# A change to a kernel

A Trainium2 kernel in raw Bass. Each change is traced through the code before it is run; then its result is given, and at the end why.

## The inputs

The reference program's inputs, by name, type and shape:

~~~text
x: float32 [128, 32, 512]
cond_128: float32 [128, 128]
L0_cond_W0: float32 [128, 128]
L0_cond_b0: float32 [128]
L0_cond_W1: float32 [128, 128]
L0_cond_b1: float32 [128]
L0_cond_W2: float32 [128, 8]
L0_cond_b2: float32 [8]
L0_cond_weight: float32 [8, 32, 32, 1]
L0_cond_bias_k: float32 [8, 32]
L0_ffn_W_base: float32 [512, 512]
L0_ffn_b_base: float32 [512]
L0_ffn_A_w: float32 [16, 512]
L0_ffn_B_w: float32 [512, 16]
L0_ffn_router_w: float32 [8, 512]
L0_ffn_cores: float32 [8, 16, 16]
~~~

## The kernel

This version passes the check below. Lines that stand in the diff are not repeated here, as marked.

~~~python
from contextlib import ExitStack
import concourse.bass as bass
from concourse import mybir
F32 = mybir.dt.float32
F32R = mybir.dt.float32r
ALU = mybir.AluOpType
ACT = mybir.ActivationFunctionType
# ... lines 8 to 14 stand in the diff
    KC = W2.shape[1]
    O = W_base.shape[0]
    E, R, _ = cores.shape
    SPT = P // CH
    TILES = BATCH * CH // P
    GROUPS = TILES // GROUP
    DC = D // P
    OH = O // 2
# ... lines 23 to 31 stand in the diff
    NBIAS = 5
    x_t = x.rearrange("(g j s) c d -> g j (s c) d", j=GROUP, s=SPT)
    out_t = out.rearrange("(g j s) c d -> g j (s c) d", j=GROUP, s=SPT)
    with ExitStack() as ctx:
        def sb(name, shape, dt=F32):
            return ctx.enter_context(nc.sbuf_tensor(name, shape, dt))
        def ps(name, shape):
            return ctx.enter_context(nc.psum_tensor(name, shape, F32))
        def sem(name):
            return ctx.enter_context(nc.semaphore(name))
        ident = sb("ident", [P, P])
        one = sb("one", [P, 1])
        gelu_one = sb("gelu_one", [P, 1])
        cond_sb = sb("cond_sb", [P, P])
        condT = sb("condT", [P, P])
        W0_sb = sb("W0_sb", [P, P])
        W1_sb = sb("W1_sb", [P, P])
        W2_sb = sb("W2_sb", [P, KC])
        b0_col = sb("b0_col", [P, 1])
        b1_col = sb("b1_col", [P, 1])
        b2_bc = sb("b2_bc", [P, KC])
        h1T = sb("h1T", [P, P])
        h2T = sb("h2T", [P, P])
        clog = sb("clog", [P, KC])
        cnmax = sb("cnmax", [P, 1])
# ... lines 57 to 73 stand in the diff
        bias_rows = sb("bias_rows", [P, TILES * P])
        Wb_sb = sb("Wb_sb", [P, O // P, D])
        ar_sb = sb("ar_sb", [SM, D])
        Bw_sb = sb("Bw_sb", [P, O // P, R])
        bb_row = sb("bb_row", [1, O])
        cores_sb = sb("cores_sb", [P, R])
# ... lines 80 to 91 stand in the diff
        tail_w = sb("tail_w", [P, O], F32R)
        x_sb = sb("x_sb", [P, GROUP, D])
        yT_h = sb("yT_h", [P, YBUFS, DC, P], F32R)
        yT_l = sb("yT_l", [P, YBUFS, DC, P], F32R)
        small = sb("small", [P, SM])
        nmax = sb("nmax", [P, 1])
        eprob = sb("eprob", [P, E])
        esum = sb("esum", [P, 1])
        rinv = sb("rinv", [P, 1])
        z = sb("z", [P, E, R])
        zT_h = sb("zT_h", [P, P], F32R)
        zT_l = sb("zT_l", [P, P], F32R)
        tail_s = sb("tail_s", [P, 2, P], F32R)
        out_sb = sb("out_sb", [P, GROUP, O])
        pm = [ps("pm0", [P, 2, 512]), ps("pm1", [P, 2, 512])]
# ... lines 107 to 118 stand in the diff
            return (px if last_tile(g, j) else pz)[:, 0:P]
        def pmT(g, j):
            return (px if last_tile(g, j) else pz)[0:BIAS, P:2 * P]
        def yT_bank(g, j):
            return pq[:, 1] if is_tile(g, j, 1) else px[:]
        ld_cond, ld_w0, ld_w1, ld_w2 = sem("ld_cond"), sem("ld_w0"), sem("ld_w1"), sem("ld_w2")
        ld_b0, ld_b1, ld_b2, ld_kw, ld_kb = sem("ld_b0"), sem("ld_b1"), sem("ld_b2"), sem("ld_kw"), sem("ld_kb")
        ld_ar, ld_bw, ld_bb = sem("ld_ar"), sem("ld_bw"), sem("ld_bb")
        ld_wb = [sem(f"ld_wb{k}") for k in range(DC)]
        ld_cores = sem("ld_cores")
# ... lines 129 to 134 stand in the diff
        ident_ok, tail_s_set = sem("ident_ok"), sem("tail_s_set")
# ... lines 136 to 151 stand in the diff
        core_h_ok, core_l_ok = sem("core_h_ok"), sem("core_l_ok")
        yT_ps, yT_h_ok = sem("yT_ps"), sem("yT_h_ok")
        yT_l_ok, y0_l_ok = sem("yT_l_ok"), sem("y0_l_ok")
        u_ps = sem("u_ps")
        small_ok, nmax_ok, eprob_ok, rinv_ok, z_ok = (
            sem("small_ok"), sem("nmax_ok"), sem("eprob_ok"), sem("rinv_ok"), sem("z_ok"))
        zT_ps, zT_h_ok, zT_l_ok = sem("zT_ps"), sem("zT_h_ok"), sem("zT_l_ok")
        mT_ps, mT_h_ok, mT_l_ok = sem("mT_ps"), sem("mT_h_ok"), sem("mT_l_ok")
# ... lines 160 to 165 stand in the diff
        def nth_of_parity(g, j):
            return g * (GROUP // 2) + j // 2
        def wait_past(eng, semaphore, n):
            if not (isinstance(n, int) and n <= 0):
                eng.wait_ge(semaphore, n)
        def back(g, j, n):
            return (g, j - n) if j >= n else (g - 1, j - n + GROUP)
        def ahead(g, j, n):
            return (g, j + n) if j + n < GROUP else (g + 1, j + n - GROUP)
        def real(g, j):
            return not isinstance(g, int) or 0 <= tile_of(g, j) < TILES
        def is_tile(g, j, t):
            return isinstance(g, int) and tile_of(g, j) == t
        def first(g, j):
            return is_tile(g, j, 0)
        def last_tile(g, j):
            return is_tile(g, j, TILES - 1)
        def run(eng, step, closing=None):
            for j in range(GROUP):
                step(0, j)
            with eng.Fori(1, GROUPS - 1) as g:
                for j in range(GROUP):
                    step(g, j)
            for j in range(GROUP - 2 if closing else GROUP):
                step(GROUPS - 1, j)
            if closing:
# ... lines 192 to 246 stand in the diff
                    for h in range(2):
                        cols = slice(h * OH, (h + 1) * OH)
                        sp.wait_ge(final_ok[j % 2], n + h + 1)
                        sp.dma_start(out_t[g, j][:, cols], out_sb[:, j, cols]).then_inc(stored[j], 16)
                else:
                    sp.wait_ge(final_ok[j % 2], n + 1)
                    sp.dma_start(out_t[g, j], out_sb[:, j, :]).then_inc(stored[j], 16)
            def step(g, j):
                if real(g, j):
                    store(g, j)
                    if real(g + 1, j):
                        sp.wait_ge(yT_ps, tile_of(g, j) + 1)
                        load_x(g + 1, j)
            run(sp, step)
            for j in range(GROUP):
                sp.wait_ge(stored[j], 16 * (GROUPS + (1 if j == GROUP - 1 else 0)))
        @block.gpsimd
        def _(pool):
            pool.memset(ident[:], 0.0).then_inc(ident_ok, 1)
            pool.wait_ge(ident_ok, 1)
            pool.affine_select(out=ident[:], in_=ident[:], compare_op=ALU.not_equal, fill=1.0, base=0,
                               pattern=[[-1, P]], channel_multiplier=1).then_inc(ident_ok, 1)
            pool.dma_start(b0_col[:], b0.unsqueeze(1)).then_inc(ld_b0, 16)
# ... lines 270 to 277 stand in the diff
            pool.dma_start(Bw_sb[:], B_w.rearrange("(c p) r -> p c r", p=P)).then_inc(ld_bw, 16)
            pool.dma_start(bb_row[:], b_base.unsqueeze(0)).then_inc(ld_bb, 16)
            pool.dma_start(cores_sb[:], cores.rearrange("e r q -> (e r) q")).then_inc(ld_cores, 16)
            pool.wait_ge(ablk_zero_p, 1)
            pool.memset(core_h[:].bitcast(F32), 0.0)
            pool.memset(core_l[:].bitcast(F32), 0.0)
            pool.memset(tail_w[:].bitcast(F32), 0.0).then_inc(zeros_set, 1)
            pool.wait_ge(zeros_set, 1)
            pool.memset(tail_s[BIAS:P].bitcast(F32), 1.0).then_inc(tail_s_set, 1)
            pool.wait_ge(tail_s_set, 1)
            pool.wait_ge(ld_bb, 16)
            pool.tensor_copy(bb_hl[0:1, 0, :], bb_row[:]).then_inc(bb_h_ok, 1)
            pool.wait_ge(bb_h_ok, 1)
# ... lines 291 to 296 stand in the diff
                par = j % 2
                wait_past(pool, brow_ok, m)
                wait_past(pool, tail_ps[par], 2 * nth_of_parity(g, j))
                pool.tensor_copy(tail_s[BIAS:BIAS + 3, par, :],
                                 bias_rows[BIAS:BIAS + 3, bass.ds(m * P, P)]).then_inc(brow_ok, 1)
            for j in range(GROUP):
                bias_rows_of(0, j)
            with pool.Fori(1, GROUPS) as g:
                for j in range(GROUP):
                    bias_rows_of(g, j)
        @block.tensor
        def _(pe):
            def mix(g, j):
                t = tile_of(g, j)
# ... lines 311 to 316 stand in the diff
                                     start=True, stop=True)
                last.then_inc(yT_ps, 1)
            def product(g, j, half, k0=0, k1=DC):
                par = j % 2
                if half == 0 and not last_tile(g, j):
                    wait_past(pe, final_ok[par], nth_of_parity(g, j))
# ... lines 323 to 329 stand in the diff
                                         start=(k == 0 and n == 0), stop=(k == DC - 1 and n == 2))
                if half == 0:
                    last.then_inc(u_ps, 1)
            def z_transpose(g, j):
                m = tile_of(g, j)
                pe.wait_ge(z_ok, m + 1)
                pe.transpose(pzT(g, j), z[:].rearrange("p e r -> p (e r)"), ident[:]).then_inc(zT_ps, 1)
            def core_product(g, j):
                pe.wait_ge(zT_l_ok, tile_of(g, j) + 1)
                for n, (s, w) in enumerate(((core_h, zT_h), (core_h, zT_l), (core_l, zT_h))):
                    last = pe.matmul(pmT(g, j), s[:], w[:], start=(n == 0), stop=(n == 2))
                last.then_inc(mT_ps, 1)
            def tail(g, j):
                m = tile_of(g, j)
                par = j % 2
                pe.wait_ge(mT_l_ok, m + 1)
                for half in range(2):
                    pe.matmul(pm_of(g, j)[:, half, 0:OH], tail_s[:, par, :],
                              tail_w[:, half * OH:(half + 1) * OH],
                              start=False, stop=True, skip_group_check=True).then_inc(tail_ps[par], 1)
            def keep_busy(n, bank=pq[:, 0]):
                for _ in range(n):
                    pe.transpose(bank[:, 0:P], ident[:], ident[:])
            def transposes_w(k):
                pe.wait_ge(ld_wb[k], 16)
                for c in range(O // P):
# ... lines 356 to 361 stand in the diff
            pe.transpose(pz[:, 0:P], cond_sb[:], ident[:]).then_inc(condT_ps, 1)
            keep_busy(WARM["condT"])
            pe.wait_ge(ld_w0, 16)
            pe.wait_ge(condT_ok, 1)
            pe.matmul(pz[:, P:2 * P], W0_sb[:], condT[:], start=True, stop=True).then_inc(h1_ps, 1)
            keep_busy(WARM["h1"])
# ... lines 368 to 436 stand in the diff
                    pe.wait_ge(bwT_l_ok, 1)
                product(g, j, 1, 0, 1)
                if real(*r):
                    tail(*r)
                product(g, j, 1, 1, DC)
                if first(g, j):
                    pe.wait_ge(aggb_col_ok, SPT)
                z_transpose(g, j)
            def closing(y, a, b):
                product(*a, 0)
                core_product(*y)
                product(*b, 0)
                tail(*y)
                z_transpose(*a)
                product(*a, 1)
                core_product(*a)
                z_transpose(*b)
                product(*b, 1, 0, DC // 2)
                tail(*a)
                core_product(*b)
                product(*b, 1, DC // 2, DC)
                tail(*b)
            run(pe, step, closing)
        @block.scalar
        def _(act):
            def high_yT(g, j):
                act.wait_ge(yT_ps, tile_of(g, j) + 1)
                act.activation(yT_h[:, j % YBUFS].rearrange("p c t -> p (c t)"), yT_bank(g, j),
                               ACT.Copy).then_inc(yT_h_ok, 1)
            def exps(g, j):
                act.wait_ge(nmax_ok, tile_of(g, j) + 1)
                act.activation(eprob[:], small[:, R:SM], ACT.Exp, bias=nmax[:, 0:1],
                               accum_out=esum[:, 0:1]).then_inc(eprob_ok, 1)
            def high_zT(g, j):
                act.wait_ge(zT_ps, tile_of(g, j) + 1)
                act.activation(zT_h[:], pzT(g, j), ACT.Copy).then_inc(zT_h_ok, 1)
            def high_mT(g, j):
                act.wait_ge(mT_ps, tile_of(g, j) + 1)
                wait_past(act, tail_ps[j % 2], 2 * nth_of_parity(g, j))
                act.activation(tail_s[0:BIAS, j % 2, :], pmT(g, j), ACT.Copy).then_inc(mT_h_ok, 1)
            def high_w(k):
# ... lines 478 to 491 stand in the diff
            act.wait_ge(h1_ps, 1)
            act.activation(h1T[:], pz[:, P:2 * P], ACT.Gelu, bias=b0_col[:, 0:1]).then_inc(h1_ok, 1)
            act.wait_ge(ld_b1, 16)
            act.wait_ge(h2_ps, 1)
# ... lines 496 to 523 stand in the diff
                for row in (HIGH, MIDDLE):
                    act.activation(tail_w[row:row + R, :], bwT, ACT.Copy,
                                   scale=SCALING).then_inc(bwT_h_ok, 1)
# ... lines 527 to 544 stand in the diff
                exps(*a)
                high_zT(*a)
                exps(*b)
                high_mT(*a)
                high_zT(*b)
                high_mT(*b)
            run(act, step, closing)
        @block.vector
        def _(dve):
            def low(out_, whole, high):
                return dve.tensor_tensor(out_, whole, high.bitcast(F32), ALU.subtract)
            def low_yT(g, j):
                dve.wait_ge(yT_h_ok, tile_of(g, j) + 1)
                low(yT_l[:, j % YBUFS].rearrange("p c t -> p (c t)"), yT_bank(g, j),
                    yT_h[:, j % YBUFS].rearrange("p c t -> p (c t)")).then_inc(yT_l_ok, 1)
            def small_columns(g, j):
                m = tile_of(g, j)
                wait_past(dve, z_ok, m)
                dve.wait_ge(u_ps, m + 1)
                dve.scalar_tensor_tensor(out=small[:], in0=wsum_s[:], scalar=aggb_col[:, bass.ds(m, 1)],
                                         in1=pm_of(g, j)[:, 0, OH:OH + SM],
                                         op0=ALU.mult, op1=ALU.add).then_inc(small_ok, 1)
                dve.wait_ge(small_ok, m + 1)
                dve.tensor_reduce(nmax[:], small[:, R:SM], AX_X, ALU.max, negate=True).then_inc(nmax_ok, 1)
            def routed(g, j):
                m = tile_of(g, j)
                dve.wait_ge(eprob_ok, m + 1)
                dve.reciprocal(rinv[:], esum[:]).then_inc(rinv_ok, 1)
                wait_past(dve, zT_ps, m)
                dve.wait_ge(rinv_ok, m + 1)
                dve.scalar_tensor_tensor(out=z[:], in0=small[:, 0:R].unsqueeze(1).to_broadcast([P, E, R]),
                                         scalar=rinv[:, 0:1], in1=eprob[:].unsqueeze(2).to_broadcast([P, E, R]),
                                         op0=ALU.mult, op1=ALU.mult).then_inc(z_ok, 1)
            def low_zT(g, j):
                dve.wait_ge(zT_h_ok, tile_of(g, j) + 1)
                low(zT_l[:], pzT(g, j), zT_h[:]).then_inc(zT_l_ok, 1)
            def low_mT(g, j):
                dve.wait_ge(brow_ok, tile_of(g, j) + 1)
                dve.wait_ge(mT_h_ok, tile_of(g, j) + 1)
                low(tail_s[MIDDLE:MIDDLE + R, j % 2, :], pmT(g, j)[MIDDLE:MIDDLE + R, :],
                    tail_s[MIDDLE:MIDDLE + R, j % 2, :]).then_inc(mT_l_ok, 1)
            def final(g, j):
                par = j % 2
                n = nth_of_parity(g, j)
                wait_past(dve, stored[j], 16 * g)
                if last_tile(g, j):
                    for h in range(2):
                        cols = slice(h * OH, (h + 1) * OH)
                        dve.wait_ge(tail_ps[par], 2 * n + h + 1)
                        dve.tensor_tensor(out_sb[:, j, cols], pm_of(g, j)[:, h, 0:OH], x_sb[:, j, cols],
                                          ALU.add).then_inc(final_ok[par], 1)
                else:
                    dve.wait_ge(tail_ps[par], 2 * (n + 1))
                    dve.tensor_tensor(out_sb[:, j, :].rearrange("p (h o) -> p h o", h=2), pm_of(g, j)[:, :, 0:OH],
# ... lines 599 to 677 stand in the diff
                                         in1=tail_w[HIGH:HIGH + R, :].bitcast(F32),
                                         op0=ALU.mult, op1=ALU.subtract).then_inc(bwT_l_ok, 1)
                dve.wait_ge(core_h_ok, 1)
                low(core_l[:, 0:R], cores_sb[:], core_h[:, 0:R])
# ... lines 682 to 687 stand in the diff
                    low_zT(*r)
# ... lines 689 to 703 stand in the diff
                low_mT(*y)
                routed(*a)
                small_columns(*b)
                low_zT(*a)
                routed(*b)
                final(*y)
                low_mT(*a)
                low_zT(*b)
                final(*a)
                low_mT(*b)
                final(*b)
            run(dve, step, closing)
_INS = ['x', 'cond_128', 'L0_cond_W0', 'L0_cond_b0', 'L0_cond_W1', 'L0_cond_b1', 'L0_cond_W2', 'L0_cond_b2',
        'L0_cond_weight', 'L0_cond_bias_k', 'L0_ffn_W_base', 'L0_ffn_b_base', 'L0_ffn_A_w', 'L0_ffn_B_w',
        'L0_ffn_router_w', 'L0_ffn_cores']
def kernel(**inputs):
    import numpy as _np
    import concourse.bacc as _bacc
    from concourse import mybir as _mybir
    from concourse.bass_utils import run_bass_kernel_spmd as _run
    nc = _bacc.Bacc("TRN2", target_bir_lowering=False, num_devices=1)
    arrays, args = {}, []
    for name in _INS:
        a = _np.ascontiguousarray(inputs[name])
        arrays[f"in_{name}_dram"] = a
        args.append(nc.dram_tensor(f"in_{name}_dram", a.shape, _mybir.dt.from_np(a.dtype), kind="ExternalInput").ap())
    out = nc.dram_tensor("out_0_dram", inputs['x'].shape, _mybir.dt.float32, kind="ExternalOutput").ap()
    adaln_ffn(nc, *args, out)
    r = _run(nc, [arrays], core_ids=[0])
    return r.results[0]["out_0_dram"]
~~~

## The check

Each version is built for the chip and then run in the instruction-level simulator with its race detector on. The run must end, and the outputs must be finite and agree with the reference within bounds. A version can fail by a data race, a semaphore race, a deadlock, NaN or inf, wrong values, a read of memory that it has not written, or a refusal by the build. The simulator fills memory that was never written with NaN and refuses most reads of bytes that still belong to an earlier tile.

## Change 1, to the kernel above

~~~diff
--- before.py
+++ after.py
@@ -8,7 +8,7 @@
 AX_X = mybir.AxisListType.X
 P = 128
 GROUP = 8
-WARM = {"start": 9, "condT": 3, "h1": 2, "h2": 4, "clog": 9, "agg2": 4, "agg3": 4}
+WARM = {"start": 9, "condT": 3, "h1": 2, "A": 8}
 def adaln_ffn(nc, x, cond, W0, b0, W1, b1, W2, b2, weight, bias_k, W_base, b_base, A_w, B_w,
               router_w, cores, out):
     BATCH, CH, D = x.shape
@@ -23,9 +23,7 @@
     SM = R + E
     COLS = (OH + SM, OH)
     SCALING = 2.0
-    KW, KB = KC * CH * CH // P, KC * CH // P
-    AC = 8
-    STACK = 3 * KC
+    NEAR = 2
     assert E * R == P and O % 2 == 0 and D % P == 0 and TILES % GROUP == 0 and BATCH == P
     HIGH, MIDDLE, LOW, BIAS = 0, 32, 64, 96
     YBUFS = 4
@@ -57,17 +55,11 @@
         cexp = sb("cexp", [P, KC])
         csum = sb("csum", [P, 1])
         crinv = sb("crinv", [P, 1])
-        att = sb("att", [P, KC])
-        att_h = sb("att_h", [P, KC], F32R)
-        att3 = sb("att3", [P, 3, KC])
-        attS = sb("attS", [STACK, P], F32R)
-        kw = sb("kw", [P, KW])
-        kw_h = sb("kw_h", [P, KW], F32R)
-        kw_l = sb("kw_l", [P, KW], F32R)
-        kb = sb("kb", [P, KB])
-        kb_h = sb("kb_h", [P, KB], F32R)
-        kb_l = sb("kb_l", [P, KB], F32R)
-        kwS = sb("kwS", [STACK, CH + 1, CH], F32R)
+        attT = sb("attT", [KC, P])
+        kw8 = sb("kw8", [KC, CH * CH])
+        kb8 = sb("kb8", [KC, CH])
+        agg_sb = sb("agg_sb", [P, CH, CH])
+        aggb_sb = sb("aggb_sb", [P, CH])
         ablk = sb("ablk", [P, TILES, SPT, CH])
         aggb_hl = sb("aggb_hl", [P, 2, CH], F32R)
         aggb_col = sb("aggb_col", [P, TILES])
@@ -80,12 +72,8 @@
         WT_h = sb("WT_h", [P, DC, 2, COLS[0]], F32R)
         WT_l = sb("WT_l", [P, DC, 2, COLS[0]], F32R)
         wsum_s = sb("wsum_s", [P, SM])
-        wsum_parts = sb("wsum_parts", [P, O // P, DC])
-        scrap = sb("scrap", [P, O // P, P])
-        scrap_ar = sb("scrap_ar", [SM, D])
-        wsum_col = sb("wsum_col", [P, O // P])
-        wsum_a = sb("wsum_a", [SM, 1])
-        wsum_hl = sb("wsum_hl", [O // P, 2, P], F32R)
+        ones_r = sb("ones_r", [P, P], F32R)
+        wsum_hl = sb("wsum_hl", [1, 2, O], F32R)
         bb_hl = sb("bb_hl", [1, 2, O], F32R)
         core_h = sb("core_h", [P, BIAS], F32R)
         core_l = sb("core_l", [P, BIAS], F32R)
@@ -107,12 +95,12 @@
         pq = ps("pq", [P, 2, 512])
         px = ps("px", [P, 512])
         pz = ps("pz", [P, 512])
-        agg_banks = [pq[:], pm[1][:], pm[0][:], pq[:]]
         w_banks = [pm[0][:, 0], pm[0][:, 1], pm[1][:, 0], pm[1][:, 1]]
-        arT = pz[:, P:P + DC * SM]
-        bwT = pm[1][0:R, 1]
-        wsumT = pm[1][0:O // P, 0, 0:P]
-        wsum_bc = pz[:, 0:SM]
+        arT = px[:, 0:DC * SM]
+        aggb_ps_tile = pz[:, 2 * P:2 * P + CH]
+        aggbT = pz[0:CH, 3 * P:4 * P]
+        bwT = pq[0:R, 0]
+        wsum = pm[1]
         def pm_of(g, j):
             return pq if last_tile(g, j) else pm[j % 2]
         def pzT(g, j):
@@ -129,6 +117,8 @@
         ld_x = [sem(f"ld_x{j}") for j in range(GROUP)]
         stored = [sem(f"stored{j}") for j in range(GROUP)]
         rows_back = sem("rows_back")
+        a_tile = [sem(f"a_tile{t}") for t in range(NEAR)]
+        a_near, a_far, aggd_in = sem("a_near"), sem("a_far"), sem("aggd_in")
         tail_rows = sem("tail_rows")
         one_set, zeros_set, ablk_zero_d, ablk_zero_p = (
             sem("one_set"), sem("zeros_set"), sem("ablk_zero_d"), sem("ablk_zero_p"))
@@ -136,16 +126,14 @@
         condT_ps, condT_ok = sem("condT_ps"), sem("condT_ok")
         h1_ps, h1_ok, h2_ps, h2_ok = sem("h1_ps"), sem("h1_ok"), sem("h2_ps"), sem("h2_ok")
         clog_ps, clog_ok, cnmax_ok, cexp_ok = sem("clog_ps"), sem("clog_ok"), sem("cnmax_ok"), sem("cexp_ok")
-        crinv_ok, att_ok, att3_ok, attT_ps, attS_ok = (
-            sem("crinv_ok"), sem("att_ok"), sem("att3_ok"), sem("attT_ps"), sem("attS_ok"))
-        kw_h_ok, kw_l_ok, kwS_back = sem("kw_h_ok"), sem("kw_l_ok"), sem("kwS_back")
-        kb_h_ok, kb_l_ok, kbS_back = sem("kb_h_ok"), sem("kb_l_ok"), sem("kbS_back")
-        aggw_ps, ablk_a, ablk_d = sem("aggw_ps"), sem("ablk_a"), sem("ablk_d")
-        aggb_ps, aggb_hl_ok, aggb_col_ok = sem("aggb_ps"), sem("aggb_hl_ok"), sem("aggb_col_ok")
+        crinv_ok, attT_ps, attT_ok = sem("crinv_ok"), sem("attT_ps"), sem("attT_ok")
+        agg_ps, agg_a, agg_d = sem("agg_ps"), sem("agg_a"), sem("agg_d")
+        aggb_ps, aggb_ok, aggbT_ps = sem("aggb_ps"), sem("aggb_ok"), sem("aggbT_ps")
+        aggb_hl_ok, aggb_col_ok = sem("aggb_hl_ok"), sem("aggb_col_ok")
         arT_ps, arT_h_ok, arT_l_ok = sem("arT_ps"), sem("arT_h_ok"), sem("arT_l_ok")
+        w0_h_ok = sem("w0_h_ok")
         wT_ps, wT_h_ok, wT_l_ok = sem("wT_ps"), sem("wT_h_ok"), sem("wT_l_ok")
-        wsum_parts_ok, wsum_last_ok, wsum_a_ok, wsum_col_ok, wsum_ps = (
-            sem("wsum_parts_ok"), sem("wsum_last_ok"), sem("wsum_a_ok"), sem("wsum_col_ok"), sem("wsum_ps"))
+        ones_set, wsum_ps = sem("ones_set"), sem("wsum_ps")
         wsum_h_ok, wsum_l_ok, wsum_s_ok = sem("wsum_h_ok"), sem("wsum_l_ok"), sem("wsum_s_ok")
         bb_h_ok, bb_l_ok = sem("bb_h_ok"), sem("bb_l_ok")
         bwT_ps, bwT_h_ok, bwT_l_ok = sem("bwT_ps"), sem("bwT_h_ok"), sem("bwT_l_ok")
@@ -160,6 +148,7 @@
         brow_ok = sem("brow_ok")
         tail_ps = [sem("tail_ps0"), sem("tail_ps1")]
         final_ok = [sem("final_ok0"), sem("final_ok1")]
+        aggd = nc.dram_tensor("aggd", (P, CH, CH), F32).ap()
         block = ctx.enter_context(nc.Block())
         def tile_of(g, j):
             return g * GROUP + j
@@ -192,55 +181,47 @@
                 closing(*((GROUPS - 1, GROUP - n) for n in (3, 2, 1)))
         @block.sync
         def _(sp):
-            def load_wb(k):
-                sp.dma_start(Wb_sb[:, :, k * P:(k + 1) * P],
-                             W_base[:, k * P:(k + 1) * P].rearrange("(c p) d -> p c d", p=P)).then_inc(ld_wb[k], 16)
-            def stack_kw(n, part):
-                sp.dma_start(kwS[n * KC:(n + 1) * KC, 0:CH, :].bitcast(F32),
-                             part[:].bitcast(F32)).then_inc(kwS_back, 16)
-            def stack_kb(n, part):
-                sp.dma_start(kwS[n * KC:(n + 1) * KC, CH, :].bitcast(F32),
-                             part[:].bitcast(F32)).then_inc(kbS_back, 16)
+            def place(t):
+                for q in range(SPT):
+                    b = t * SPT + q
+                    sp.dma_start(ablk[q * CH:(q + 1) * CH, t, q, :], agg_sb[b:b + 1, :, :]).then_inc(a_tile[t], 16)
+            def place_many(t0, t1, done):
+                for q in range(SPT):
+                    sp.dma_start(ablk[q * CH:(q + 1) * CH, t0:t1, q, :],
+                                 aggd.rearrange("(t s) i o -> s i t o", s=SPT)[q, :, t0:t1, :]).then_inc(done, 16)
             def load_x(g, j):
                 sp.dma_start(x_sb[:, j, :], x_t[g, j]).then_inc(ld_x[j], 16)
             sp.dma_start(cond_sb[:], cond).then_inc(ld_cond, 16)
             sp.dma_start(W0_sb[:], W0).then_inc(ld_w0, 16)
-            sp.dma_start(kw[:], weight.rearrange("k (h o) i one -> (k h) (o i one)", h=P // KC)).then_inc(ld_kw, 16)
             sp.dma_start(W1_sb[:], W1).then_inc(ld_w1, 16)
-            load_wb(0)
-            sp.wait_ge(kw_h_ok, 1)
-            stack_kw(0, kw_h)
-            stack_kw(1, kw_h)
-            sp.wait_ge(kw_l_ok, 1)
-            stack_kw(2, kw_l)
-            load_wb(1)
-            load_wb(2)
-            load_wb(3)
-            load_x(0, 0)
-            load_x(0, 1)
-            sp.wait_ge(kb_h_ok, 1)
-            stack_kb(0, kb_h)
-            stack_kb(1, kb_h)
-            sp.wait_ge(kb_l_ok, 1)
-            stack_kb(2, kb_l)
-            load_x(0, 2)
-            load_x(0, 3)
+            sp.dma_start(kw8[:], weight.rearrange("k o i one -> k (o i one)")).then_inc(ld_kw, 16)
+            for j in range(4):
+                load_x(0, j)
+            sp.wait_ge(ablk_zero_d, 1)
+            sp.wait_ge(agg_d, 1)
+            sp.wait_ge(agg_a, 1)
+            for t in range(NEAR):
+                place(t)
+            sp.dma_start(aggd, agg_sb[:]).then_inc(aggd_in, 16)
             sp.wait_ge(aggb_hl_ok, 2)
             for r, part in enumerate((0, 1, 0)):
                 sp.dma_start(bias_rows[BIAS + r:BIAS + r + 1, :],
                              aggb_hl[:, part, :].bitcast(F32)).then_inc(rows_back, 16)
+            sp.wait_ge(aggd_in, 16)
+            place_many(NEAR, GROUP, a_near)
             sp.wait_ge(zeros_set, 1)
             sp.wait_ge(bb_l_ok, 1)
             sp.dma_start(tail_w[BIAS + 3:BIAS + NBIAS, :].bitcast(F32),
                          bb_hl[:].rearrange("p r o -> p (r o)").bitcast(F32)).then_inc(tail_rows, 16)
-            load_x(0, 4)
             sp.wait_ge(wsum_h_ok, 1)
             sp.wait_ge(wsum_l_ok, 1)
             for r, part in enumerate((0, 0, 1)):
                 sp.dma_start(tail_w[BIAS + r:BIAS + r + 1, :].bitcast(F32),
                              wsum_hl[:, part, :].bitcast(F32)).then_inc(tail_rows, 16)
-            for j in range(5, GROUP):
+            for j in range(4, GROUP):
                 load_x(0, j)
+            sp.wait_ge(ablk_zero_p, 1)
+            place_many(GROUP, TILES, a_far)
             def store(g, j):
                 n = nth_of_parity(g, j)
                 if last_tile(g, j):
@@ -270,8 +251,9 @@
             pool.dma_start(b1_col[:], b1.unsqueeze(1)).then_inc(ld_b1, 16)
             pool.dma_start(W2_sb[:], W2).then_inc(ld_w2, 16)
             pool.dma_start(b2_bc[:], b2.unsqueeze(0).to_broadcast([P, KC])).then_inc(ld_b2, 16)
-            pool.dma_start(kb[:], bias_k.rearrange("k (h o) -> (k h) o", h=P // KC)).then_inc(ld_kb, 16)
+            pool.dma_start(kb8[:], bias_k).then_inc(ld_kb, 16)
             pool.wait_ge(ident_ok, 2)
+            pool.memset(ones_r[:].bitcast(F32), 1.0).then_inc(ones_set, 1)
             pool.memset(ablk[:, TILES // 2:TILES], 0.0).then_inc(ablk_zero_p, 1)
             pool.dma_start(ar_sb[0:R, :], A_w).then_inc(ld_ar, 16)
             pool.dma_start(ar_sb[R:SM, :], router_w).then_inc(ld_ar, 16)
@@ -291,6 +273,11 @@
             pool.tensor_tensor(bb_hl[0:1, 1, :], bb_row[:], bb_hl[0:1, 0, :].bitcast(F32),
                                ALU.subtract).then_inc(bb_l_ok, 1)
             pool.wait_ge(bb_l_ok, 1)
+            pool.wait_ge(aggb_ok, 1)
+            pool.tensor_copy(aggb_hl[:, 0, :], aggb_sb[:]).then_inc(aggb_hl_ok, 1)
+            pool.wait_ge(aggb_hl_ok, 1)
+            pool.tensor_tensor(aggb_hl[:, 1, :], aggb_sb[:], aggb_hl[:, 0, :].bitcast(F32),
+                               ALU.subtract).then_inc(aggb_hl_ok, 1)
             pool.wait_ge(rows_back, 16 * 3)
             def bias_rows_of(g, j):
                 m = tile_of(g, j)
@@ -311,6 +298,12 @@
                 pe.wait_ge(ld_x[j], 16 * (g + 1))
                 if not is_tile(g, j, 1):
                     wait_past(pe, yT_l_ok, t - 1)
+                if isinstance(g, int) and t < NEAR:
+                    pe.wait_ge(a_tile[t], 16 * SPT)
+                if is_tile(g, j, NEAR):
+                    pe.wait_ge(a_near, 16 * SPT)
+                if is_tile(g, j, GROUP):
+                    pe.wait_ge(a_far, 16 * SPT)
                 moving = ablk[:, bass.ds(t, 1), :, :].rearrange("p t s o -> p (t s o)")
                 for k in range(DC):
                     last = pe.matmul(yT_bank(g, j)[:, k * P:(k + 1) * P], x_sb[:, j, k * P:(k + 1) * P], moving,
@@ -323,7 +316,6 @@
                 for k in range(k0, k1):
                     if first(g, j) and half == 0:
                         pe.wait_ge(y0_l_ok, k // (DC // 2) + 1)
-                        pe.wait_ge(wT_l_ok, k + 1)
                     for n, (s, w) in enumerate(((yT_h, WT_h), (yT_h, WT_l), (yT_l, WT_h))):
                         last = pe.matmul(pm_of(g, j)[:, half, 0:COLS[half]], s[:, j % YBUFS, k, :],
                                          w[:, k, half, 0:COLS[half]],
@@ -356,6 +348,19 @@
                     last = pe.transpose(w_banks[k][:, c * P:(c + 1) * P],
                                         Wb_sb[:, c, k * P:(k + 1) * P], ident[:])
                 last.then_inc(wT_ps, 1)
+            def transposes_bw():
+                pe.wait_ge(ld_bw, 16)
+                for c in range(O // P):
+                    last = pe.transpose(bwT[:, c * P:(c + 1) * P], Bw_sb[:, c, :], ident[:])
+                last.then_inc(bwT_ps, 1)
+            def column_sums():
+                pe.wait_ge(ones_set, 1)
+                for half in range(2):
+                    for k in range(DC):
+                        for n, w in enumerate((WT_h, WT_l)):
+                            last = pe.matmul(wsum[:, half, 0:COLS[half]], ones_r[:], w[:, k, half, 0:COLS[half]],
+                                             start=(k == 0 and n == 0), stop=(k == DC - 1 and n == 1))
+                last.then_inc(wsum_ps, 1)
             pe.wait_ge(ident_ok, 2)
             keep_busy(WARM["start"])
             pe.wait_ge(ld_cond, 16)
@@ -368,69 +373,48 @@
             pe.wait_ge(ld_w1, 16)
             pe.wait_ge(h1_ok, 1)
             pe.matmul(pz[:, 0:P], W1_sb[:], h1T[:], start=True, stop=True).then_inc(h2_ps, 1)
-            keep_busy(WARM["h2"])
+            transposes_w(0)
             pe.wait_ge(ld_w2, 16)
             pe.wait_ge(h2_ok, 1)
             pe.matmul(pz[:, P:P + KC], h2T[:], W2_sb[:], start=True, stop=True).then_inc(clog_ps, 1)
-            transposes_w(0)
-            keep_busy(WARM["clog"])
-            pe.wait_ge(att3_ok, 2)
-            pe.transpose(pz[0:STACK, 0:P], att3[:].rearrange("p n k -> p (n k)"), ident[:]).then_inc(attT_ps, 1)
             transposes_w(1)
-            pe.wait_ge(kwS_back, 16 * 3)
-            pe.wait_ge(attS_ok, 1)
-            for n, banks in enumerate(agg_banks):
-                if n == 2:
-                    keep_busy(WARM["agg2"], px)
-                    pe.wait_ge(wT_l_ok, 2)
-                if n == 3:
-                    keep_busy(WARM["agg3"], px)
-                    pe.wait_ge(ablk_a, 1)
-                for c in range(AC):
-                    last = pe.matmul(banks[0:CH, c // 4, (c % 4) * P:(c % 4 + 1) * P], kwS[:, n * AC + c, :], attS[:],
-                                     start=True, stop=True)
-                last.then_inc(aggw_ps, 1)
-            pe.wait_ge(ablk_d, 1)
             transposes_w(2)
+            pe.wait_ge(cexp_ok, 1)
+            pe.transpose(pz[0:KC, 0:P], cexp[:], ident[:]).then_inc(attT_ps, 1)
             transposes_w(3)
+            pe.wait_ge(ld_kw, 16)
+            pe.wait_ge(attT_ok, 1)
+            for h in range(2):
+                pe.matmul(pq[:, h], attT[:], kw8[:, h * 512:(h + 1) * 512], start=True, stop=True).then_inc(agg_ps, 1)
+            pe.wait_ge(ld_kb, 16)
+            pe.matmul(aggb_ps_tile, attT[:], kb8[:], start=True, stop=True).then_inc(aggb_ps, 1)
             pe.wait_ge(ld_ar, 32)
             for k in range(DC):
                 last = pe.transpose(arT[:, k * SM:(k + 1) * SM], ar_sb[:, k * P:(k + 1) * P], ident[0:SM, 0:SM])
             last.then_inc(arT_ps, 1)
-            pe.wait_ge(ablk_a, 3)
-            pe.wait_ge(ablk_d, 2)
+            pe.wait_ge(aggb_ok, 1)
+            pe.transpose(aggbT, aggb_sb[:], ident[:]).then_inc(aggbT_ps, 1)
+            pe.wait_ge(agg_d, 1)
+            transposes_bw()
+            pe.wait_ge(wT_l_ok, DC)
+            pe.wait_ge(arT_l_ok, 1)
+            column_sums()
+            keep_busy(WARM["A"], pm[0][:, 0])
             mix(0, 0)
+            pe.wait_ge(agg_a, 1)
             mix(0, 1)
-            pe.wait_ge(arT_l_ok, 1)
-            pe.wait_ge(kbS_back, 16 * 3)
-            pe.matmul(pz[:, 2 * P:2 * P + CH], attS[:], kwS[:, CH, :], start=True, stop=True)
-            pe.matmul(pz[0:CH, 3 * P:4 * P], kwS[:, CH, :], attS[:], start=True, stop=True)
-            pe.wait_ge(wsum_a_ok, 1)
-            pe.matmul(wsum_bc, wsum_a[:].to_broadcast([SM, P]), ident[0:SM, 0:SM],
-                      start=True, stop=True).then_inc(aggb_ps, 1)
-            def transposes_bw():
-                pe.wait_ge(ld_bw, 16)
-                for c in range(O // P):
-                    last = pe.transpose(bwT[:, c * P:(c + 1) * P], Bw_sb[:, c, :], ident[:])
-                last.then_inc(bwT_ps, 1)
-            def column_sums():
-                pe.wait_ge(wsum_col_ok, 1)
-                pe.transpose(wsumT, wsum_col[:], ident[:]).then_inc(wsum_ps, 1)
             def step(g, j):
                 r = back(g, j, 1)
                 if first(*r):
+                    pe.wait_ge(wsum_s_ok, 1)
                     pe.wait_ge(wsum_l_ok, 1)
                     pe.wait_ge(yT_l_ok, 1)
                 product(g, j, 0)
-                if first(g, j):
-                    transposes_bw()
                 if first(*r):
                     pe.wait_ge(core_l_ok, 1)
                 if real(*r):
                     core_product(*r)
                 mix(*ahead(g, j, 2))
-                if first(g, j):
-                    column_sums()
                 if first(*r):
                     pe.wait_ge(tail_rows, 64)
                 if first(*r):
@@ -478,14 +462,9 @@
                 act.wait_ge(wT_ps, k + 1)
                 act.activation(WT_h[:, k, :, 0:OH], w_banks[k].rearrange("p (h o) -> p h o", h=2),
                                ACT.Copy).then_inc(wT_h_ok, 1)
-            def block_diagonal(n, b0=0, b1=2):
-                act.wait_ge(aggw_ps, n + 1)
-                c0, c1 = n * AC + b0 * AC // 2, n * AC + b1 * AC // 2
-                from_ps = agg_banks[n][0:CH, b0:b1].rearrange("p b (c t s) -> p t (b c) s", c=AC // 2, s=SPT)
-                for s in range(SPT):
-                    last = act.activation(ablk[s * CH:(s + 1) * CH, :, s, c0:c1], from_ps[:, :, :, s],
-                                          ACT.Copy)
-                last.then_inc(ablk_a, 1)
+            for k in range(DC):
+                act.dma_start(Wb_sb[:, :, k * P:(k + 1) * P],
+                              W_base[:, k * P:(k + 1) * P].rearrange("(c p) d -> p c d", p=P)).then_inc(ld_wb[k], 16)
             act.wait_ge(one_set, 1)
             act.activation(gelu_one[:], one[:], ACT.Gelu)
             act.wait_ge(ld_b0, 16)
@@ -496,28 +475,17 @@
             act.activation(h2T[:], pz[:, 0:P], ACT.Gelu, bias=b1_col[:, 0:1]).then_inc(h2_ok, 1)
             act.wait_ge(cnmax_ok, 1)
             act.activation(cexp[:], clog[:], ACT.Exp, bias=cnmax[:, 0:1], accum_out=csum[:, 0:1]).then_inc(cexp_ok, 1)
-            high_w(0)
-            act.wait_ge(attT_ps, 1)
-            act.activation(attS[:], pz[0:STACK, 0:P], ACT.Copy).then_inc(attS_ok, 1)
             high_w(1)
-            act.wait_ge(ablk_zero_d, 1)
-            act.wait_ge(ablk_zero_p, 1)
-            block_diagonal(0)
-            block_diagonal(2)
-            block_diagonal(3, 0, 1)
+            act.wait_ge(agg_ps, 2)
+            act.wait_ge(crinv_ok, 1)
+            act.activation(agg_sb[:, :, CH // 2:CH].rearrange("p i o -> p o i"),
+                           pq[:, 1].rearrange("p (o i) -> p o i", i=CH), ACT.Copy,
+                           scale=crinv[:, 0:1]).then_inc(agg_a, 1)
             high_w(2)
             high_w(3)
             act.wait_ge(arT_ps, 1)
             act.activation(WT_h[:, :, 0, OH:OH + SM], arT.rearrange("p (c s) -> p c s", c=DC),
                            ACT.Copy).then_inc(arT_h_ok, 1)
-            act.activation(scrap_ar[:], ar_sb[:], ACT.Copy,
-                           accum_out=wsum_a[:, 0:1]).then_inc(wsum_a_ok, 1)
-            high_yT(0, 0)
-            high_yT(0, 1)
-            act.wait_ge(ld_wb[DC - 1], 16)
-            for c in range(O // P):
-                act.activation(scrap[:, c, :], Wb_sb[:, c, (DC - 1) * P:DC * P], ACT.Copy,
-                               accum_out=wsum_parts[:, c, DC - 1:DC]).then_inc(wsum_last_ok, 1)
             def low_rank_weights():
                 act.wait_ge(bwT_ps, 1)
                 act.wait_ge(zeros_set, 1)
@@ -527,18 +495,19 @@
                 act.wait_ge(ld_cores, 16)
                 act.activation(core_h[:].rearrange("p (n c) -> p n c", n=3)[:, :, 0:R],
                                cores_sb[:].unsqueeze(1).to_broadcast([P, 3, R]), ACT.Copy).then_inc(core_h_ok, 1)
+            low_rank_weights()
+            act.wait_ge(wsum_ps, 1)
+            act.activation(wsum_hl[:, 0, :].rearrange("p (h o) -> p h o", h=2), wsum[0:1, :, 0:OH],
+                           ACT.Copy).then_inc(wsum_h_ok, 1)
+            high_yT(0, 0)
+            high_yT(0, 1)
             def step(g, j):
                 r = back(g, j, 1)
                 if real(*r):
                     high_zT(*r)
                     high_mT(*r)
                 exps(g, j)
-                if first(g, j):
-                    act.wait_ge(wsum_ps, 1)
-                    act.activation(wsum_hl[:, 0, :], wsumT, ACT.Copy).then_inc(wsum_h_ok, 1)
                 high_yT(*ahead(g, j, 2))
-                if first(g, j):
-                    low_rank_weights()
             def closing(y, a, b):
                 high_zT(*y)
                 high_mT(*y)
@@ -599,79 +568,45 @@
                                       x_sb[:, j, :].rearrange("p (h o) -> p h o", h=2),
                                       ALU.add).then_inc(final_ok[par], 1)
             def low_w(k):
-                dve.wait_ge(wT_h_ok, k + 1)
+                if k == 0:
+                    dve.wait_ge(w0_h_ok, 1)
+                else:
+                    dve.wait_ge(wT_h_ok, k)
                 low(WT_l[:, k, :, 0:OH], w_banks[k].rearrange("p (h o) -> p h o", h=2),
                     WT_h[:, k, :, 0:OH]).then_inc(wT_l_ok, 1)
-            def sum_w(k):
-                dve.wait_ge(ld_wb[k], 16)
-                dve.tensor_reduce(wsum_parts[:, :, k], Wb_sb[:, :, k * P:(k + 1) * P], AX_X,
-                                  ALU.add).then_inc(wsum_parts_ok, 1)
-            def block_diagonal(n, b0=0, b1=2):
-                dve.wait_ge(aggw_ps, n + 1)
-                c0, c1 = n * AC + b0 * AC // 2, n * AC + b1 * AC // 2
-                from_ps = agg_banks[n][0:CH, b0:b1].rearrange("p b (c t s) -> p t (b c) s", c=AC // 2, s=SPT)
-                for s in range(SPT):
-                    last = dve.tensor_copy(ablk[s * CH:(s + 1) * CH, :, s, c0:c1], from_ps[:, :, :, s])
-                last.then_inc(ablk_d, 1)
             dve.memset(one[:], 1.0).then_inc(one_set, 1)
             dve.memset(ablk[:, 0:TILES // 2], 0.0).then_inc(ablk_zero_d, 1)
             dve.wait_ge(condT_ps, 1)
             dve.tensor_copy(condT[:], pz[:, 0:P]).then_inc(condT_ok, 1)
-            dve.wait_ge(ld_kw, 16)
-            dve.tensor_copy(kw_h[:], kw[:]).then_inc(kw_h_ok, 1)
-            dve.wait_ge(kw_h_ok, 1)
-            low(kw_l[:], kw[:], kw_h[:]).then_inc(kw_l_ok, 1)
-            sum_w(0)
+            dve.wait_ge(wT_ps, 1)
+            dve.tensor_copy(WT_h[:, 0, :, 0:OH], w_banks[0].rearrange("p (h o) -> p h o", h=2)).then_inc(w0_h_ok, 1)
             dve.wait_ge(ld_b2, 16)
             dve.wait_ge(clog_ps, 1)
             dve.tensor_tensor(clog[:], pz[:, P:P + KC], b2_bc[:], ALU.add).then_inc(clog_ok, 1)
             dve.wait_ge(clog_ok, 1)
             dve.tensor_reduce(cnmax[:], clog[:], AX_X, ALU.max, negate=True).then_inc(cnmax_ok, 1)
+            low_w(0)
+            dve.wait_ge(attT_ps, 1)
+            dve.tensor_copy(attT[:], pz[0:KC, 0:P]).then_inc(attT_ok, 1)
             dve.wait_ge(cexp_ok, 1)
             dve.reciprocal(crinv[:], csum[:]).then_inc(crinv_ok, 1)
+            low_w(1)
+            dve.wait_ge(agg_ps, 1)
             dve.wait_ge(crinv_ok, 1)
-            dve.tensor_scalar(att_h[:], cexp[:], crinv[:, 0:1], None, ALU.mult).then_inc(att_ok, 1)
-            dve.tensor_scalar(att[:], cexp[:], crinv[:, 0:1], None, ALU.mult).then_inc(att_ok, 1)
-            dve.wait_ge(att_ok, 2)
-            dve.tensor_copy(att3[:, 0::2, :], att_h[:].bitcast(F32).unsqueeze(1).to_broadcast([P, 2, KC])
-                            ).then_inc(att3_ok, 1)
-            low(att3[:, 1, :], att[:], att_h[:]).then_inc(att3_ok, 1)
-            low_w(0)
-            dve.wait_ge(ld_kb, 16)
-            dve.tensor_copy(kb_h[:], kb[:]).then_inc(kb_h_ok, 1)
-            dve.wait_ge(kb_h_ok, 1)
-            low(kb_l[:], kb[:], kb_h[:]).then_inc(kb_l_ok, 1)
-            sum_w(1)
-            low_w(1)
-            dve.wait_ge(ablk_zero_d, 1)
-            dve.wait_ge(ablk_zero_p, 1)
-            block_diagonal(1)
-            sum_w(2)
-            block_diagonal(3, 1, 2)
+            dve.tensor_scalar(agg_sb[:, :, 0:CH // 2].rearrange("p i o -> p o i"),
+                              pq[:, 0].rearrange("p (o i) -> p o i", i=CH), crinv[:, 0:1], None,
+                              ALU.mult).then_inc(agg_d, 1)
+            dve.wait_ge(aggb_ps, 1)
+            dve.tensor_scalar(aggb_sb[:], aggb_ps_tile, crinv[:, 0:1], None, ALU.mult).then_inc(aggb_ok, 1)
             low_w(2)
             low_w(3)
             dve.wait_ge(arT_h_ok, 1)
             low(WT_l[:, :, 0, OH:OH + SM], arT.rearrange("p (c s) -> p c s", c=DC),
                 WT_h[:, :, 0, OH:OH + SM]).then_inc(arT_l_ok, 1)
-            dve.wait_ge(yT_h_ok, 1)
-            for c in (0, DC // 2):
-                low(yT_l[:, 0, c:c + DC // 2].rearrange("p c t -> p (c t)"), px[:, c * P:(c + DC // 2) * P],
-                    yT_h[:, 0, c:c + DC // 2].rearrange("p c t -> p (c t)")).then_inc(y0_l_ok, 1)
-            dve.wait_ge(aggb_ps, 1)
-            dve.tensor_copy(aggb_hl[:, 0, :], pz[:, 2 * P:2 * P + CH]).then_inc(aggb_hl_ok, 1)
-            dve.wait_ge(aggb_hl_ok, 1)
-            low(aggb_hl[:, 1, :], pz[:, 2 * P:2 * P + CH], aggb_hl[:, 0, :]).then_inc(aggb_hl_ok, 1)
-            for s in range(SPT):
-                dve.tensor_copy(aggb_col[s * CH:(s + 1) * CH, :],
-                                pz[0:CH, 3 * P:4 * P].rearrange("p (t s) -> p s t", s=SPT)[:, s, :]
-                                ).then_inc(aggb_col_ok, 1)
-            dve.tensor_copy(wsum_s[:], wsum_bc).then_inc(wsum_s_ok, 1)
-            low_yT(0, 1)
-            dve.wait_ge(wsum_parts_ok, DC - 1)
-            dve.wait_ge(wsum_last_ok, O // P)
-            dve.tensor_reduce(wsum_col[:], wsum_parts[:], AX_X, ALU.add).then_inc(wsum_col_ok, 1)
-            dve.wait_ge(wsum_s_ok, 1)
-            dve.wait_ge(aggb_col_ok, SPT)
+            dve.wait_ge(aggbT_ps, 1)
+            for q in range(SPT):
+                dve.tensor_copy(aggb_col[q * CH:(q + 1) * CH, :],
+                                aggbT.rearrange("p (t s) -> p s t", s=SPT)[:, q, :]).then_inc(aggb_col_ok, 1)
             def low_rank_weights():
                 dve.wait_ge(bwT_h_ok, 2)
                 dve.scalar_tensor_tensor(out=tail_w[LOW:LOW + R, :], in0=bwT, scalar=SCALING,
@@ -682,6 +617,19 @@
                 for row in (MIDDLE, LOW):
                     last = low(core_l[:, row:row + R], cores_sb[:], core_h[:, 0:R])
                 last.then_inc(core_l_ok, 1)
+            low_rank_weights()
+            dve.wait_ge(wsum_ps, 1)
+            dve.tensor_copy(wsum_s[:], wsum[:, 0, OH:OH + SM]).then_inc(wsum_s_ok, 1)
+            dve.wait_ge(wsum_h_ok, 1)
+            low(wsum_hl[:, 1, :].rearrange("p (h o) -> p h o", h=2), wsum[0:1, :, 0:OH],
+                wsum_hl[:, 0, :].rearrange("p (h o) -> p h o", h=2)).then_inc(wsum_l_ok, 1)
+            dve.wait_ge(yT_h_ok, 1)
+            for c in (0, DC // 2):
+                low(yT_l[:, 0, c:c + DC // 2].rearrange("p c t -> p (c t)"), px[:, c * P:(c + DC // 2) * P],
+                    yT_h[:, 0, c:c + DC // 2].rearrange("p c t -> p (c t)")).then_inc(y0_l_ok, 1)
+            low_yT(0, 1)
+            dve.wait_ge(wsum_s_ok, 1)
+            dve.wait_ge(aggb_col_ok, SPT)
             def step(g, j):
                 r = back(g, j, 1)
                 if real(*r):
@@ -689,15 +637,10 @@
                 small_columns(g, j)
                 if real(*r):
                     low_mT(*r)
-                if first(g, j):
-                    dve.wait_ge(wsum_h_ok, 1)
-                    low(wsum_hl[:, 1, :], wsumT, wsum_hl[:, 0, :]).then_inc(wsum_l_ok, 1)
                 routed(g, j)
                 if real(*r):
                     final(*r)
                 low_yT(*ahead(g, j, 2))
-                if first(g, j):
-                    low_rank_weights()
             def closing(y, a, b):
                 low_zT(*y)
                 small_columns(*a)
~~~

### Trace

1. The hunks, in order.
- WARM loses "h2", "clog", "agg2" and "agg3" and gains "A".
- KW, KB, AC and STACK go; NEAR = 2 arrives.
- Buffers: att*, kw*, kb*, kwS, wsum_parts, wsum_col, wsum_a and scraps out; attT, kw8, kb8, agg_sb, aggb_sb, ones_r in; wsum_hl becomes [1, 2, O].
- PSUM: arT moves to px, bwT to pq bank 0, wsum to both banks of pm1, the aggb tiles stay in pz.
- Semaphores: a_tile, a_near, a_far, aggd_in, attT_ok, w0_h_ok, agg_ps/a/d, aggb_ok, aggbT_ps, ones_set. DRAM tensor aggd.
- sync: place and place_many fill ablk. gpsimd: ones_r and aggb_hl.
- tensor: new prologue, waits in mix, wT_l_ok gone from product.
- scalar: loads of Wb_sb, half of agg_sb, wsum_hl high part. vector: the rest, and low_rank_weights moved forward.

2. Sizes. `kw8[:, h * 512:(h + 1) * 512]` for two halves fills CH*CH = 1024 when CH = 32. Then SPT = 4, TILES = 32, GROUPS = 4. Each half holds 16 values of o. Both outputs, `agg_sb[:, :, 0:CH // 2].rearrange("p i o -> p o i")` and the upper half, match `(o i)` with o first, so agg_sb[b, i, o] gets its values. Unnormalised cexp is transposed, and both consumers scale by crinv per batch row. Aggregate and bias are both right.

3. Does the block diagonal get its bytes, and after the zeros? place(0) writes ablk[q*32.., 0, q, :] from batch q, place(1) from batches 4 to 7. Both follow `sp.wait_ge(ablk_zero_d, 1)`, `agg_d` and `agg_a`. The middle range is 2 to 7, still in the half zeroed by vector (0 to 15). The last range, 8 to 31, crosses both halves and follows `sp.wait_ge(ablk_zero_p, 1)`. The DRAM round trip waits `aggd_in` at 16. The Trainium skill says only the full DMA increment shows that data landed; each a_* semaphore has four DMAs and is waited at 64, the sum of all. No partial count can pass.

4. Do the mix waits fire? Tiles 0 and 1 wait a_tile, tile 2 waits a_near. Tile 8 is reached through `ahead(0, 6, 2)` = (1, 0) with integer g, so a_far is met outside the loop. Later tiles follow in tensor order. Closed.

5. Is there a cycle? Tensor: transposes_w(0) needs ld_wb[0], issued first by scalar. clog needs h2_ok. The cexp transpose needs scalar's Exp, which needs cnmax from vector; vector's earlier wait `wT_ps, 1` is met before clog. attT_ok follows low_w(0), which needs only vector's own w0_h_ok. agg_ps reaches 2 with no need of high_w(2). Scalar then takes agg and high_w(2), (3). Vector's low_w(k) waits wT_h_ok at k, which fits high_w(1..3) giving 1..3. arT precedes arT_h_ok, aggbT precedes aggb_col, and bwT is issued before tensor waits wT_l_ok 4. Scalar's low rank needs bwT_ps and zeros_set; pool sets zeros_set before it waits aggb_ok.

6. Continuation after wsum_ps: scalar gives wsum_h_ok, then high_yT(0, 0) and (0, 1). Vector gives wsum_s, wsum_l, y0_l_ok twice, then yT_l_ok 1. mix(0, 2) needs yT_l_ok 1 and a_near; sync needs aggb_hl_ok 2 from pool, which depends only on ld_bb and aggb_ok. ld_x[4] follows wsum_l_ok, and tail_rows still collects 16*4. No cycle closes.

7. PSUM reuse. pz: the attT transpose follows cexp_ok, hence vector's read of clog; aggb follows attT_ok; aggbT follows aggb_ok; z_transpose(0, 0) waits aggb_col_ok 4. px: mix(0, 0) follows arT_l_ok. pq bank 0: transposes_bw follows agg_d; bank 1: mix(0, 1) follows agg_a. pm1: column_sums follows wT_l_ok 4, whose lows follow every high. pm0 bank 0 carries keep_busy("A") after the same wait. Tile 1 overwrites pm1 only after `wsum_s_ok` and `wsum_l_ok`, the latter implying wsum_h. No overwrite is early.

8. Same-bank use by two engines. The agg split puts vector on pq bank 0 and scalar on bank 1, with tensor writing bank 1 while vector reads bank 0: separate banks. bwT is read by scalar, then by vector after `bwT_h_ok, 2`. The wsum pair is different: scalar reads `wsum[0:1, :, 0:OH]` and vector reads `wsum[:, 0, OH:OH + SM]`, both released by wsum_ps. That is pm1 bank 0, quadrant 0, and no wait orders the two. The Trainium skill counts even two reads there as a collision on the chip. The columns are disjoint and neither is a write, so no byte is raced; a checker that models bank contention between readers would object.

9. wsum values. Column sums of WT_h and WT_l by ones_r give every partition the sum over D; partition 0 supplies wsum_hl in (h o) order, and columns OH.. supply wsum_s. Start is set once per bank, at k = 0, n = 0, and both groups sit in different banks. ones_r is set by gpsimd and waited by `ones_set`. WT_h block 0 comes from vector and is covered by low_w(0); the A/router columns by arT_l_ok. product therefore needs no wT_l_ok wait of its own.

10. New operands. gpsimd touches only SBUF: aggb_sb after aggb_ok, and aggb_hl part 0 after its own increment. The scalar Copy takes crinv after `crinv_ok`. The [128, 32] transpose gives [32, 128] in pz, and cexp gives [8, 128]. Stationary attT has 8 partitions as kw8 and kb8 do. kw8 is waited by ld_kw, kb8 by ld_kb. A 512-column fp32 output fills exactly one bank. SBUF growth is about 4 KiB net, small.

11. Weighing. Deadlock, counts, values and overwrites close on printed waits. The riskiest new DMA reads and writes close on agg_d, agg_a, the zero waits and the full 64 counts. What remains is the read against read in pm1 bank 0 of step 8, a possible bank conflict without a shared byte. A finding of a bank conflict is the main alternative; a pass is the likelier forecast.

Verdict before the run: it passes the check (chance of passing: 63 in 100).

### Result

The version failed with a data race.

~~~text
PsumBankConflict: PSUM bank conflict (core 0): Activation READ(pm1) and the earlier DVE READ(pm1) both use PSUM bank 2, partitions 0-31, and nothing orders them: the earlier instruction is DVE instruction #24 and engine Activation is only synchronized with DVE instructions through #15.
Prior Instruction I-1996 : DVE TensorCopy wait:S[wsum_ps]>=1 out=[dt.float32@wsum_s_set:[[24, 128], [1, 24]]] in=[dt.float32@pm1_set+256:[[1024, 128], [1, 24]]]  update:S[wsum_s_ok]++1
Current Instruction I-1676 : ACT Activation wait:S[wsum_ps]>=1 out=[dt.float32r@wsum_hl_set:[[1024, 1], [1, 512]]] in=[dt.float32@pm1_set:[[1024, 1], [512, 2], [1, 256]], 0, 1, 0] func=ActivationFunctionType.Copy  update:S[wsum_h_ok]++1
~~~

## Trying a fix

Step 8 found it: the message's DVE #24 is the `wsum_s` copy, the Activation is the `wsum_h_ok` read, and bank 2 is `pm1` bank 0. A repair can order them; moving vector's existing `wsum_h_ok` wait ahead of its copy does so without a new semaphore.

~~~diff
--- before.py
+++ after.py
@@ -620,6 +620,6 @@
             low_rank_weights()
             dve.wait_ge(wsum_ps, 1)
+            dve.wait_ge(wsum_h_ok, 1)
             dve.tensor_copy(wsum_s[:], wsum[:, 0, OH:OH + SM]).then_inc(wsum_s_ok, 1)
-            dve.wait_ge(wsum_h_ok, 1)
             low(wsum_hl[:, 1, :].rearrange("p (h o) -> p h o", h=2), wsum[0:1, :, 0:OH],
                 wsum_hl[:, 0, :].rearrange("p (h o) -> p h o", h=2)).then_inc(wsum_l_ok, 1)
~~~

Scalar's read of both `pm1` banks completes before either vector read starts. Scalar reaches `wsum_h_ok` after `wsum_ps` and its low-rank work, none of which needs `wsum_s_ok`, so no cycle forms, and no count changes. The other new shared banks, `px` for arT and `pq` for bwT, already chain scalar before vector. The remaining risk is a later fault in the aggregate DMAs or the steady loop that this stop hid. Chance of passing: 85 in 100.

The patched version passed the check.

The run confirms that the order of the two `pm1` reads was all the check still lacked; the patched version was not run on a chip. The patch cures the fault. It gives up the overlap of vector's `wsum_s` copy, which reads only the first bank of `pm1`, with scalar's read, an overlap that is safe only while scalar reads the second bank. Scalar could wait for `wsum_s_ok` before its read instead, which gives up the same overlap.

## Why change 1 failed

The deciding rule is that two engines on one PSUM bank and the same 32 partitions need an order, reads included. It is the message's rule, and the Trainium skill's PSUM page states it too, for disjoint columns as well.

Before the change `wsum_bc` lay in pz and `wsumT` in pm1, so vector's copy and scalar's read used different banks, and vector's `low` on `wsumT` followed `wsum_h_ok`.

A run on a chip would go wrong when the reads overlap: the skill reports `PSUM_COLLISION`, status 1004, with mostly wrong data in colliding reads, ScalarE read against VectorE read included.

The trace in hindsight. Step 8 found the exact pair, "both released by wsum_ps", and then step 11 discounted it as "a possible bank conflict without a shared byte". It assumed without checking that the check might look only at shared bytes. The page step 8 cites makes bank and quadrant the unit, and the check's list of failures does not exempt reads that share no byte. Two reads with the same single wait and nothing to order them were enough to forecast a failure.

Step 7's "No overwrite is early" holds for pm1, but it tests writes against reads only. Step 8's "no byte is raced" is true and beside the point.

Step 10's "about 4 KiB net" is too high. With the trace's KC = 8 and with D = O = 512, the new buffers and the growth of `wsum_hl` add 12,544 bytes per partition, and the buffers that go give back 9,868, of which `kwS` is 4,224. The net growth is 2,676 bytes, before any padding. It does not bear on the result, and the patched version passed with the same buffers.

To carry over. When a change lets two engines reach one PSUM tensor, compare their accesses, reads and writes alike, by bank and 32-partition quadrant. Where both coincide, require waits that order the two, even if both only read and the columns are disjoint.
